# A change to a kernel

A Trainium2 kernel in Tile. Each change is traced through the code before it is run; then its result is given, and at the end why.

## The reference

~~~python
import numpy as np
import jax
import jax.numpy as jnp
def _softmax(x, axis=-1):
    return jax.nn.softmax(x, axis=axis)
def _gelu(x):
    return jax.nn.gelu(x, approximate=True)
def _silu(x):
    return jax.nn.silu(x)
def _sigmoid(x):
    return jax.nn.sigmoid(x)
def _layernorm(x, axis=-1, eps=1e-5):
    m = jnp.mean(x, axis=axis, keepdims=True)
    v = jnp.var(x, axis=axis, keepdims=True)
    return (x - m) / jnp.sqrt(v + eps)
def _scatter_add(tgt, idx, src, axis=0):
    return tgt.at[idx].add(src)
def _segment_sum(src, seg, n):
    return jax.ops.segment_sum(src, seg, n)
kernel_name = 'mk_conv_preact_d2_conv_nchw256_d268d0'
def setup_inputs(seed: int = 0):
    np.random.seed(seed)
    _w = jnp.asarray
    def _rec_inputs():
        import jax
        import jax.numpy as jnp
        _gk = jax.random.key(seed)
        x = 7.22e-05 + 1 * jax.random.normal(jax.random.fold_in(_gk, 1), (32, 256, 32, 32), jnp.float32)
        return x
    x = _rec_inputs()
    def _L0_conv_setup():
        import jax, jax.numpy as jnp
        import numpy as np
        EXP_BITS = 5
        MAN_BITS = 10
        STRIDE = 1
        PAD = 1
        def float_quantize(x, exp_bits=EXP_BITS, man=MAN_BITS):
            emax = 2 ** (exp_bits - 1) - 1
            emin = 1 - emax
            ax = jnp.abs(x)
            e = jnp.floor(jnp.log2(jnp.where(ax > 0, ax, 1.0)))
            e = jnp.clip(e, emin, emax)
            scale = jnp.exp2(e - man)
            q = jnp.round(x / scale) * scale
            maxval = (2.0 - 2.0 ** (-man)) * 2.0 ** emax
            q = jnp.clip(q, -maxval, maxval)
            return jnp.where(ax > 0, q, jnp.zeros_like(x))
        def quant_gemm(a, b):
            return float_quantize(float_quantize(a) @ float_quantize(b))
        def _unfold(x, kh, kw):
            p = jax.lax.conv_general_dilated_patches(x, (kh, kw), (STRIDE, STRIDE), [(PAD, PAD), (PAD, PAD)])
            B, CK, Ho, Wo = p.shape
            a = p.reshape(B, CK, Ho * Wo).transpose(0, 2, 1)
            return (a, Ho, Wo)
        key = jax.random.key(seed)
        k1, k2, k3 = jax.random.split(key, 3)
        B, C, H, W = (32, 256, 32, 32)
        O, K = (256, 3)
        fan_in = C * K * K
        bound = 1.0 / np.sqrt(fan_in)
        x = jax.random.normal(k1, (B, C, H, W), dtype=jnp.float32)
        weight = jax.random.uniform(k2, (O, C, K, K), dtype=jnp.float32, minval=-bound, maxval=bound)
        bias = jax.random.uniform(k3, (O,), dtype=jnp.float32, minval=-bound, maxval=bound)
        return {'x': x, 'weight': weight, 'bias': bias}
    _L0_conv_all = _L0_conv_setup()
    _L0_conv_in = {k: v for k, v in _L0_conv_all.items() if k in ('weight', 'bias', )}
    del _L0_conv_all
    def _L1_conv_setup():
        import jax, jax.numpy as jnp
        import numpy as np
        K = 7
        PAD = 3
        G = 16
        GC = 16
        BN_EPS = 1e-05
        key = jax.random.key(seed)
        ks = jax.random.split(key, 6)
        C = 256
        Cr = C // 4
        O2 = K * K * G
        x = jax.random.normal(ks[0], (4, C, 56, 56), dtype=jnp.float32)
        w1 = jax.random.normal(ks[1], (Cr, C), dtype=jnp.float32) * (1.0 / np.sqrt(C))
        bn_gamma = jnp.ones((Cr,), dtype=jnp.float32)
        bn_beta = jnp.zeros((Cr,), dtype=jnp.float32)
        bn_mean = jax.random.normal(ks[2], (Cr,), dtype=jnp.float32) * 0.1
        bn_var = jax.random.uniform(ks[3], (Cr,), dtype=jnp.float32, minval=0.5, maxval=1.5)
        w2 = jax.random.normal(ks[4], (O2, Cr), dtype=jnp.float32) * (1.0 / np.sqrt(Cr))
        b2 = jnp.zeros((O2,), dtype=jnp.float32)
        return {'x': x, 'w1': w1, 'bn_gamma': bn_gamma, 'bn_beta': bn_beta, 'bn_mean': bn_mean, 'bn_var': bn_var, 'w2': w2, 'b2': b2}
    _L1_conv_all = _L1_conv_setup()
    _L1_conv_in = {k: v for k, v in _L1_conv_all.items() if k in ('w1', 'bn_gamma', 'bn_beta', 'bn_mean', 'bn_var', 'w2', 'b2', )}
    del _L1_conv_all
    return {
        "x": x,
        "L0_conv_weight": _L0_conv_in["weight"],
        "L0_conv_bias": _L0_conv_in["bias"],
        "L1_conv_w1": _L1_conv_in["w1"],
        "L1_conv_bn_gamma": _L1_conv_in["bn_gamma"],
        "L1_conv_bn_beta": _L1_conv_in["bn_beta"],
        "L1_conv_bn_mean": _L1_conv_in["bn_mean"],
        "L1_conv_bn_var": _L1_conv_in["bn_var"],
        "L1_conv_w2": _L1_conv_in["w2"],
        "L1_conv_b2": _L1_conv_in["b2"],
    }
def reference(x, L0_conv_weight, L0_conv_bias, L1_conv_w1, L1_conv_bn_gamma, L1_conv_bn_beta, L1_conv_bn_mean, L1_conv_bn_var, L1_conv_w2, L1_conv_b2):
    import jax
    import jax.numpy as jnp
    def _L0_conv_ref(x, weight, bias):
        import jax, jax.numpy as jnp
        import numpy as np
        EXP_BITS = 5
        MAN_BITS = 10
        STRIDE = 1
        PAD = 1
        def float_quantize(x, exp_bits=EXP_BITS, man=MAN_BITS):
            emax = 2 ** (exp_bits - 1) - 1
            emin = 1 - emax
            ax = jnp.abs(x)
            e = jnp.floor(jnp.log2(jnp.where(ax > 0, ax, 1.0)))
            e = jnp.clip(e, emin, emax)
            scale = jnp.exp2(e - man)
            q = jnp.round(x / scale) * scale
            maxval = (2.0 - 2.0 ** (-man)) * 2.0 ** emax
            q = jnp.clip(q, -maxval, maxval)
            return jnp.where(ax > 0, q, jnp.zeros_like(x))
        def quant_gemm(a, b):
            return float_quantize(float_quantize(a) @ float_quantize(b))
        def _unfold(x, kh, kw):
            p = jax.lax.conv_general_dilated_patches(x, (kh, kw), (STRIDE, STRIDE), [(PAD, PAD), (PAD, PAD)])
            B, CK, Ho, Wo = p.shape
            a = p.reshape(B, CK, Ho * Wo).transpose(0, 2, 1)
            return (a, Ho, Wo)
        B = x.shape[0]
        O, C, kh, kw = weight.shape
        a, Ho, Wo = _unfold(x, kh, kw)
        a2 = a.reshape(B * Ho * Wo, C * kh * kw)
        w2 = weight.reshape(O, -1)
        out = quant_gemm(a2, w2.T) + bias[None, :]
        out = out.reshape(B, Ho * Wo, O).transpose(0, 2, 1)
        return out.reshape(B, O, Ho, Wo)
    def _L1_conv_ref(x, w1, bn_gamma, bn_beta, bn_mean, bn_var, w2, b2):
        import jax, jax.numpy as jnp
        import numpy as np
        K = 7
        PAD = 3
        G = 16
        GC = 16
        BN_EPS = 1e-05
        b, C, H, W = x.shape
        y = jnp.einsum('oc,bchw->bohw', w1, x)
        scale = bn_gamma * jax.lax.rsqrt(bn_var + BN_EPS)
        y = jax.nn.relu(y * scale[None, :, None, None] + (bn_beta - bn_mean * scale)[None, :, None, None])
        w = jnp.einsum('oc,bchw->bohw', w2, y) + b2[None, :, None, None]
        w = w.reshape(b, G, K * K, H, W)
        xp = jnp.pad(x, ((0, 0), (0, 0), (PAD, PAD), (PAD, PAD)))
        patches = jnp.stack([xp[:, :, i:i + H, j:j + W] for i in range(K) for j in range(K)], axis=2)
        patches = patches.reshape(b, G, GC, K * K, H, W)
        out = jnp.einsum('bgkhw,bgckhw->bgchw', w, patches)
        return out.reshape(b, C, H, W)
    def _gn(v, G=32, eps=1e-5):
        B_, C_, H_, W_ = v.shape
        g = v.reshape(B_, G, C_ // G, H_, W_)
        m = jnp.mean(g, axis=(2, 3, 4), keepdims=True)
        s = jnp.var(g, axis=(2, 3, 4), keepdims=True)
        return ((g - m) / jnp.sqrt(s + eps)).reshape(v.shape)
    def _ln_c(v, eps=1e-6):
        m = jnp.mean(v, axis=1, keepdims=True)
        s = jnp.var(v, axis=1, keepdims=True)
        return (v - m) / jnp.sqrt(s + eps)
    def _ln_t(v, eps=1e-5):
        m = jnp.mean(v, axis=-1, keepdims=True)
        s = jnp.var(v, axis=-1, keepdims=True)
        return (v - m) / jnp.sqrt(s + eps)
    def _to_tokens(v):
        B_, C_, H_, W_ = v.shape
        return v.reshape(B_, C_, H_ * W_).transpose(0, 2, 1)
    def _from_tokens(t, like):
        B_, C_, H_, W_ = like.shape
        return t.transpose(0, 2, 1).reshape(B_, C_, H_, W_)
    x = x + _L0_conv_ref(_gn(x), L0_conv_weight, L0_conv_bias)
    x = x + _L1_conv_ref(_gn(x), L1_conv_w1, L1_conv_bn_gamma, L1_conv_bn_beta, L1_conv_bn_mean, L1_conv_bn_var, L1_conv_w2, L1_conv_b2)
    return x
~~~

## The kernel

This version passes the check below.

~~~python
from contextlib import ExitStack
import concourse.bass as bass
import concourse.tile as tile
from concourse import mybir
from concourse.masks import make_identity
from concourse._compat import with_exitstack
F16 = mybir.dt.float16
F32 = mybir.dt.float32
AF = mybir.ActivationFunctionType
ALU = mybir.AluOpType
P = 128
B, C, H, W = 32, 256, 32, 32
N = H * W
NT = 512
RT = NT // W
CH = C // P
K0, PAD0 = 3, 1
K1, PAD1 = 7, 3
TAPS = K1 * K1
CR = 64
G = 16
GC = C // G
GN = 8
GN_EPS = 1e-5
BN_EPS = 1e-5
F16_MAX = 65504.0
XR = 4
M = H // XR
JB = W // XR
WIN = XR + K1 - 1
WB = G * WIN
WPIX = WIN * WB
SW = K1 * G
S = H + 2 * PAD1
T = 4
TW = P // T
PAIR = 3 * GC
PAIRS = G // 2
BANKS = N // NT
WR = 4
WC = 8
NBAND = 3
NPIX = 5
FRONT = -52
LOAD = -56
LEAD = 12
@with_exitstack
def tile_quant_conv_then_involution(
    ctx: ExitStack,
    tc: tile.TileContext,
    x: bass.AP,
    w0: bass.AP,
    bias0: bass.AP,
    w1: bass.AP,
    bn_gamma: bass.AP,
    bn_beta: bass.AP,
    bn_mean: bass.AP,
    bn_var: bass.AP,
    w2: bass.AP,
    b2: bass.AP,
    out: bass.AP,
):
    nc = tc.nc
    PSUM = bass.MemoryType.PSUM
    const = ctx.enter_context(tc.tile_pool(name="const", bufs=1))
    xpool = ctx.enter_context(tc.tile_pool(name="xpool", bufs=5))
    small = ctx.enter_context(tc.tile_pool(name="small", bufs=2))
    work = ctx.enter_context(tc.tile_pool(name="work", bufs=2))
    dram = ctx.enter_context(tc.tile_pool(name="dram", bufs=1, space=bass.MemoryType.DRAM))
    ps_w = ctx.enter_context(tc.tile_pool(name="ps_w", bufs=1, space=PSUM))
    ps_acc = ctx.enter_context(tc.tile_pool(name="ps_acc", bufs=1, space=PSUM))
    ps_c = ctx.enter_context(tc.tile_pool(name="ps_c", bufs=1, space=PSUM))
    ps_m = ctx.enter_context(tc.tile_pool(name="ps_m", bufs=1, space=PSUM))
    def load_x(b):
        xt = xpool.tile([P, CH, N], F32, tag="x", name=f"x_{b}")
        for h in range(CH):
            nc.sync.dma_start(xt[:, h], x[b, h * P : (h + 1) * P])
        return xt
    def rsqrt(v, shape, tag):
        s = small.tile(shape, F32, tag=f"{tag}_s", name=f"{tag}_s")
        nc.scalar.activation(s, v, AF.Sqrt)
        r = small.tile(shape, F32, tag=f"{tag}_r", name=f"{tag}_r")
        nc.vector.reciprocal(r, s)
        t = small.tile(shape, F32, tag=f"{tag}_t", name=f"{tag}_t")
        nc.vector.tensor_mul(t, r, r)
        nc.vector.tensor_mul(t, t, v)
        nc.vector.tensor_scalar(t, t, -0.5, 1.5, ALU.mult, ALU.add)
        o = small.tile(shape, F32, tag=f"{tag}_o", name=f"{tag}_o")
        nc.vector.tensor_mul(o, r, t)
        return o
    x_tiles = {0: load_x(0)}
    avg = const.tile([P, P], F32, name="avg")
    nc.gpsimd.memset(avg, 1.0 / (GN * N))
    avg_g = avg.rearrange("p (g r) -> p g r", r=GN)
    for base, mult, step in ((0, 1, -GN), (GN - 1, -1, GN)):
        nc.gpsimd.affine_select(
            out=avg_g,
            in_=avg_g,
            compare_op=ALU.is_ge,
            fill=0.0,
            base=base,
            pattern=[[step, P // GN], [0, GN]],
            channel_multiplier=mult,
        )
    ident = const.tile([P, P], F32, name="ident")
    make_identity(nc, ident)
    xq = const.tile([P, CH, H, W], F16, name="xq")
    eps = const.tile([P, 1], F32, name="eps")
    nc.gpsimd.memset(eps, GN_EPS)
    three_halves = const.tile([P, 1], F32, name="three_halves")
    nc.gpsimd.memset(three_halves, 1.5)
    y_sb = [const.tile([P, N // 2], F32, name=f"y_{i}") for i in range(2)]
    bands = [const.tile([P, W, G, WIN], F32, name=f"band_{i}") for i in range(NBAND)]
    for t in bands[CH:]:
        nc.gpsimd.memset(t, 0.0)
    pixels = [const.tile([P, 2, PAIRS, PAIR], F32, name=f"pixels_{i}") for i in range(NPIX)]
    for t in pixels:
        nc.gpsimd.memset(t, 0.0)
    w_sb = const.tile([P, 2, S, G, WIN], F32, name="w_sb")
    nc.vector.memset(w_sb, 0.0)
    wd = dram.tile([H, S, K1 + PAD1, WB], F32, name="wd")
    acc = [ps_acc.tile([P, BANKS, W, H // BANKS], F32, name=f"acc_{h}") for h in range(CH)]
    wq = const.tile([P, CH, K0 * K0, C], F16, name="wq")
    for kh in range(CH):
        wf = bands[kh].rearrange("p j g r -> p (j g r)")[:, : K0 * K0 * C].rearrange("p (k c) -> p k c", c=C)
        nc.sync.dma_start(wf, w0[kh * P : (kh + 1) * P])
        nc.vector.tensor_scalar(wq[:, kh], wf, F16_MAX, -F16_MAX, ALU.min, ALU.max)
        nc.gpsimd.memset(bands[kh], 0.0)
    w2_sb = const.tile([P, K1, SW], F32, name="w2_sb")
    for i in range(2):
        nc.sync.dma_start(w2_sb[i * CR : (i + 1) * CR], w2)
    b2_sb = const.tile([P, 2, SW], F32, name="b2_sb")
    for dj in range(K1):
        t, e = divmod(dj, 2)
        nc.sync.dma_start(b2_sb[t * TW : (t + 1) * TW, e], b2[dj].partition_broadcast(TW))
    bias_sb = const.tile([P, CH], F32, name="bias_sb")
    nc.sync.dma_start(bias_sb, bias0.rearrange("(h p) -> p h", p=P))
    w1_sb = const.tile([P, CH, CR], F32, name="w1_sb")
    nc.sync.dma_start(w1_sb, w1.rearrange("(h p) o -> p h o", p=P))
    bn = const.tile([P, 4], F32, name="bn")
    for i, v in enumerate((bn_gamma, bn_beta, bn_mean, bn_var)):
        for r in range(2):
            nc.sync.dma_start(bn[r * CR : (r + 1) * CR, i : i + 1], v.unsqueeze(1))
    bn_ve = const.tile([P, 1], F32, name="bn_ve")
    nc.vector.tensor_scalar(bn_ve, bn[:, 3:4], BN_EPS, None, ALU.add)
    bn_r = rsqrt(bn_ve, [P, 1], "bn")
    bn_scale = const.tile([P, 1], F32, name="bn_scale")
    nc.vector.tensor_mul(bn_scale, bn[:, 0:1], bn_r)
    bn_shift = const.tile([P, 1], F32, name="bn_shift")
    nc.vector.tensor_mul(bn_shift, bn[:, 2:3], bn_scale)
    nc.vector.tensor_sub(bn_shift, bn[:, 1:2], bn_shift)
    zeros = bands[NBAND - 1].rearrange("p j g r -> p (j g r)")
    n = H * S * WPIX // P
    flat = bass.AP(tensor=wd.tensor, offset=wd.offset, ap=[[n, P], [1, n]])
    for i in range(0, n, 4 * W * WB // 5):
        e = min(n, i + 4 * W * WB // 5)
        nc.sync.dma_start(flat[:, i:e], zeros[:, : e - i])
    class GroupNorm:
        def begin(self, parts):
            self.parts = parts
            self.sums = small.tile([P, parts, CH], F32, tag=f"sums_{parts}", name="sums")
        def add_up(self, src, part, h, n0, n1, func, bias=0.0):
            junk = work.tile([P, NT], F32, tag="qb", name="junk", bufs=1).bitcast(F16)
            nc.scalar.activation(
                junk[:, n0:n1], src[:, h, n0:n1], func, bias=bias, accum_out=self.sums[:, part, h : h + 1]
            )
        def group(self):
            pg = ps_m.tile([P, NT], F32, tag="m", name="pg")
            for i in range(self.parts):
                nc.tensor.matmul(
                    pg[:, :CH], avg, self.sums[:, i, :], start=i == 0, stop=i == self.parts - 1
                )
            return pg[:, :CH]
        def means(self):
            self.m = small.tile([P, CH], F32, tag="mean", name="mean")
            nc.scalar.mul(self.m, self.group(), -1.0)
        def squares(self, src):
            self.begin(1)
            for h in range(CH):
                self.add_up(src, 0, h, 0, N, AF.Square, self.m[:, h : h + 1])
        def variances(self):
            pv = self.group()
            self.s = small.tile([P, CH], F32, tag="s", name="s")
            nc.scalar.activation(self.s, pv, AF.Sqrt, bias=eps)
            self.ve = small.tile([P, CH], F32, tag="ve", name="ve")
            nc.scalar.activation(self.ve, pv, AF.Identity, bias=eps)
        def scales(self):
            self.r = small.tile([P, CH], F32, tag="r", name="r")
            nc.vector.reciprocal(self.r, self.s)
        def apply(self, parts):
            t = small.tile([P, CH], F32, tag="t", name="t")
            nc.scalar.activation(t, self.r, AF.Square)
            w = small.tile([P, CH], F32, tag="w", name="w")
            for h in range(CH):
                nc.scalar.mul(w[:, h : h + 1], t[:, h : h + 1], self.ve[:, h : h + 1])
            u = small.tile([P, CH], F32, tag="u", name="u")
            nc.scalar.activation(u, w, AF.Identity, bias=three_halves, scale=-0.5)
            rstd = small.tile([P, CH], F32, tag="rstd", name="rstd")
            off = small.tile([P, CH], F32, tag="off", name="off")
            for h in range(CH):
                one = slice(h, h + 1)
                nc.scalar.mul(rstd[:, one], u[:, one], self.r[:, one])
                nc.scalar.mul(off[:, one], self.m[:, one], rstd[:, one])
                for dst, src in parts:
                    nc.scalar.activation(dst(h), src(h), AF.Identity, bias=off[:, one], scale=rstd[:, one])
    LATER = 1
    CONV = (0, 9, 0, 9)
    def front(b):
        xt = x_tiles[b]
        def stages(n):
            for _ in range(n):
                yield
        gn = GroupNorm()
        gn.begin(1)
        for h in range(CH):
            gn.add_up(xt, 0, h, 0, N, AF.Identity)
        yield from stages(3)
        yield LATER
        gn.means()
        gn.squares(xt)
        yield from stages(2)
        yield LATER
        gn.variances()
        yield
        gn.scales()
        yield from stages(2)
        gn.apply([(lambda h: xq[:, h], lambda h: xt[:, h].rearrange("p (r c) -> p r c", c=W))])
        gn = GroupNorm()
        gn.begin(N // NT)
        units = [(nt, mh) for nt in range(N // NT) for mh in range(CH)]
        for s in range(4 * len(units) + 3):
            u, i = divmod(s, 4)
            if u < len(units):
                nt, mh = units[u]
                if i == 1:
                    pc = ps_c.tile([P, NT], F32, tag="pc", name="pc")
                for n in range(sum(CONV[:i]), sum(CONV[: i + 1])):
                    k = n if n < K0 * K0 else CH * K0 * K0 - 1 - n
                    kh, k = n // (K0 * K0), (k + K0 * K0 // 2) % (K0 * K0)
                    di, dj = k // K0 - PAD0, k % K0 - PAD0
                    r0, r1 = max(nt * RT, -di), min((nt + 1) * RT, H - di)
                    c0, c1 = max(0, -dj), min(W, W - dj)
                    nc.tensor.matmul(
                        pc.rearrange("p (r c) -> p r c", c=W)[:, r0 - nt * RT : r1 - nt * RT, c0:c1],
                        wq[:, kh, k, mh * P : (mh + 1) * P],
                        xq[:, kh, r0 + di : r1 + di, c0 + dj : c1 + dj],
                        start=n == 0,
                        stop=n == CH * K0 * K0 - 1,
                    )
            u, i = divmod(s - 4, 4)
            if 0 <= u < len(units) and i < 3:
                nt, mh = units[u]
                cols = slice(nt * NT, (nt + 1) * NT)
                if i == 0:
                    q = work.tile([P, NT], F16, tag="q", name="q", bufs=1)
                    nc.vector.tensor_scalar(q, pc, F16_MAX, -F16_MAX, ALU.min, ALU.max)
                    qb = work.tile([P, NT], F32, tag="qb", name="qb", bufs=1)
                    nc.scalar.activation(qb, q, AF.Identity, bias=bias_sb[:, mh : mh + 1])
                elif i == 1:
                    nc.vector.tensor_tensor(xt[:, mh, cols], qb, xt[:, mh, cols], ALU.add)
                else:
                    gn.add_up(xt, nt, mh, nt * NT, (nt + 1) * NT, AF.Identity)
            yield
        yield from stages(2)
        yield LATER
        gn.means()
        gn.squares(xt)
        yield from stages(2)
        yield LATER
        gn.variances()
        yield
        gn.scales()
        yield from stages(2)
        xn = work.tile([P, CH, N], F32, tag="xn", name=f"xn_{b}", bufs=1)
        gn.apply(
            [
                (
                    lambda h, q=q: xn[:, h].rearrange("p (m b q j) -> p q m b j", b=JB, q=XR, j=XR)[:, q],
                    lambda h, q=q: xt[:, h].rearrange("p (m q b j) -> p q m b j", q=XR, b=JB, j=XR)[:, q],
                )
                for q in range(XR)
            ]
        )
        yield from stages(3)
        py = ps_m.tile([P, NT], F32, tag="m", name="py")
        for m in range(M):
            for kh in range(CH):
                px = xn[:, kh, m * P : (m + 1) * P].rearrange("p (b q j) -> p q b j", q=XR, j=XR)
                for i in range(2):
                    nc.tensor.matmul(
                        py[i * CR : (i + 1) * CR, m * CR : (m + 1) * CR],
                        w1_sb[:, kh, :],
                        px[:, 2 * i : 2 * i + 2],
                        start=kh == 0,
                        stop=kh == CH - 1,
                    )
        nc.scalar.activation(y_sb[b % 2], py, AF.Relu, bias=bn_shift, scale=bn_scale)
        yield from stages(5)
        for m in range(0, M, 2):
            yield
            pt = ps_m.tile([P, 2, C], F32, tag="m", name="pt")
            for i in range(2):
                for h in range(CH):
                    nc.tensor.transpose(
                        pt[:, i, h * P : (h + 1) * P], xn[:, h, (m + i) * P : (m + i + 1) * P], ident
                    )
            to = pixels[(b * M + m) // 2 % NPIX].rearrange("p i a (v c) -> p (i a) v c", c=GC)
            nc.scalar.copy(to[:, :, ::2], pt.rearrange("p i (a v c) -> p (i a) v c", v=2, c=GC))
            yield
    def weights(b, r0):
        pws = [ps_w.tile([P, 2, 2, SW], F32, tag=f"pw{i}", name=f"pw{i}") for i in range(2)]
        for r in range(2):
            for t in range(T):
                for i in range(2):
                    half = slice(i * CR, (i + 1) * CR)
                    dj = slice(2 * t, min(2 * t + 2, K1))
                    nc.tensor.matmul(
                        pws[i][t * TW : (t + 1) * TW, r, : dj.stop - dj.start],
                        y_sb[b % 2][half, (r0 // 2 + r) * W : (r0 // 2 + r + 1) * W],
                        w2_sb[half, dj],
                        start=True,
                        stop=True,
                    )
        for i in range(2):
            for e in range(2):
                p = P if e == 0 else (K1 // 2) * TW
                to = w_sb[:p, e]
                to = bass.AP(
                    tensor=to.tensor,
                    offset=to.offset + (r0 + 2 * i) * WB + K1 - 1,
                    ap=[to.ap[0], [WB, 2], [WB - 1, K1], [WIN, G]],
                )
                by = "p r (d g) -> p r d g"
                bias = b2_sb[:p, e].unsqueeze(1).to_broadcast([p, 2, SW])
                nc.vector.tensor_tensor(
                    to, pws[i][:p, :, e].rearrange(by, g=G), bias.rearrange(by, g=G), ALU.add
                )
    def scatter(s0, s1):
        for dj in range(K1):
            t, e = divmod(dj, 2)
            to = bass.AP(
                tensor=wd.tensor,
                offset=wd.offset + s0 * S * WPIX + dj * WPIX + (K1 - 1 - dj) * WB,
                ap=[[WPIX, TW], [S * WPIX, s1 - s0], [1, WB]],
            )
            at = w_sb[t * TW : (t + 1) * TW, e, s0 + PAD1 : s1 + PAD1]
            nc.sync.dma_start(to, at.rearrange("p s g r -> p s (g r)"))
    def load_band(b, m):
        band = bands[(b * M + m) % NBAND]
        for jb in range(JB):
            j0, j1 = max(0, jb * XR - PAD1), min(W, jb * XR - PAD1 + WIN)
            first = j0 - (jb * XR - PAD1)
            src = bass.AP(
                tensor=wd.tensor,
                offset=wd.offset + (m * XR * S + jb * XR + PAD1) * WPIX + first * WB,
                ap=[[S * WPIX - 1, XR], [WPIX - WB, XR], [1, (j1 - j0) * WB]],
            )
            p = XR * XR
            nc.gpsimd.dma_start(
                band[jb * p : (jb + 1) * p, j0:j1].rearrange("p j g r -> p (j g r)"), src
            )
    def sums(b, m):
        band = bands[(b * M + m) % NBAND]
        px = pixels[(b * M + m) // 2 % NPIX][:, m % 2]
        top = m * XR - PAD1
        bank_rows = H // BANKS
        for h in range(CH):
            for v in range(2):
                cuts = [top, bank_rows, top + WIN] if v else [top, top + WIN - XR if m else top, bank_rows, top + WIN]
                cuts = sorted({min(max(r, 0), H) for r in cuts if top <= r <= top + WIN})
                for r0, r1 in zip(cuts, cuts[1:]):
                    k = r0 // bank_rows
                    first = max(0, (k * bank_rows - WIN + PAD1) // XR + 1)
                    last = min(M - 1, ((k + 1) * bank_rows - 1 + PAD1) // XR)
                    for t in range(T):
                        a = h * T + t
                        g = 2 * a + v
                        nc.tensor.matmul(
                            acc[h][t * TW : (t + 1) * TW, k, :, r0 - k * bank_rows : r1 - k * bank_rows],
                            px[:, a, v * GC : v * GC + TW],
                            band[:, :, g, r0 - top : r1 - top],
                            start=(m, v) == (first, 0),
                            stop=(m, v) == (last, 1),
                        )
    def finish(b, k):
        xt = x_tiles[b]
        cols = slice(k * NT, (k + 1) * NT)
        for h in range(CH):
            at = xt[:, h, cols].rearrange("p (r c) -> p r c", c=W)
            nc.vector.tensor_tensor(at, acc[h][:, k].rearrange("p c r -> p r c"), at, ALU.add)
        nc.sync.dma_start(out[b].rearrange("(h p) n -> p h n", p=P)[:, :, cols], xt[:, :, cols])
        if k == BANKS - 1:
            x_tiles.pop(b)
    per = 2 * M
    def due(n, lag):
        b, i = divmod(n - lag, per)
        return (b, i) if 0 <= b < B else (None, None)
    with tc.manual_schedule():
        fronts = {}
        for n in range(FRONT, B * per + 2):
            b, i = due(n, FRONT)
            if i == 0:
                fronts[b] = front(b)
            later = list(fronts)
            for part in range(2):
                for b in list(later):
                    got = next(fronts[b], fronts)
                    if got is fronts:
                        fronts.pop(b)
                    if got is not LATER:
                        later.remove(b)
            b, i = due(n, 0)
            if b is not None and i % 2 == 0:
                sums(b, i // 2)
            for k in range(BANKS):
                b, i = due(n, 2 * min(M - 1, ((k + 1) * (H // BANKS) - 1 + PAD1) // XR) + 1)
                if i == 0:
                    finish(b, k)
            b, i = due(n, -LEAD)
            if b is not None and i % 2 == 0:
                weights(b, i // 2 * WR)
            b, i = due(n, -LEAD + 1)
            if b is not None and i % (2 * WC // WR) == 2 * WC // WR - 2:
                r1 = (i // 2 + 1) * WR
                scatter(max(0, r1 - WC - PAD1), r1 - PAD1 if r1 < H else H)
            b, i = due(n, LOAD)
            if i == 0 and b > 0:
                x_tiles[b] = load_x(b)
            b, i = due(n, -2 * NBAND + 1)
            if b is not None and i % 2 == 0:
                load_band(b, i // 2)
_OUT = (B, C, H, W)
def kernel(**inputs):
    import numpy as np
    import concourse.bacc as bacc
    from concourse.bass_utils import run_bass_kernel_spmd
    v = {name: np.asarray(a) for name, a in inputs.items()}
    w2 = v["L1_conv_w2"].reshape(G, K1, K1, CR).transpose(3, 2, 1, 0).reshape(CR, K1, K1 * G)
    b2 = v["L1_conv_b2"].reshape(G, K1, K1).transpose(2, 1, 0).reshape(K1, K1 * G)
    laid_out = {
        "x": v["x"].reshape(B, C, N),
        "w0": v["L0_conv_weight"].transpose(1, 2, 3, 0).reshape(C, K0 * K0, C),
        "bias0": v["L0_conv_bias"],
        "w1": v["L1_conv_w1"].T,
        "bn_gamma": v["L1_conv_bn_gamma"],
        "bn_beta": v["L1_conv_bn_beta"],
        "bn_mean": v["L1_conv_bn_mean"],
        "bn_var": v["L1_conv_bn_var"],
        "w2": w2,
        "b2": b2,
    }
    nc = bacc.Bacc("TRN2", target_bir_lowering=False, num_devices=1)
    arrays, args = {}, []
    for name, a in laid_out.items():
        a = np.ascontiguousarray(a)
        arrays[f"in_{name}"] = a
        args.append(nc.dram_tensor(f"in_{name}", a.shape, mybir.dt.from_np(a.dtype), kind="ExternalInput").ap())
    args.append(nc.dram_tensor("out_0", (B, C, N), F32, kind="ExternalOutput").ap())
    with tile.TileContext(nc) as tc:
        tile_quant_conv_then_involution(tc, *args)
    r = run_bass_kernel_spmd(nc, [arrays], core_ids=[0])
    return r.results[0]["out_0"].reshape(_OUT)
~~~

## The check

Each version is built for the chip and then run in the instruction-level simulator with its race detector on. The run must end, and the outputs must be finite and agree with the reference within bounds. A version can fail by a data race, a semaphore race, a deadlock, NaN or inf, wrong values, a read of memory that it has not written, or a refusal by the build. The simulator fills memory that was never written with NaN and refuses most reads of bytes that still belong to an earlier tile. Tile gives a tile its slot at its first write; tiles of one tag take their slots in the order in which the code first writes them, while other ready work may be reordered; a deadlock over slots is found when the kernel is built.

## Change 1, to the kernel above

~~~diff
--- before.py
+++ after.py
@@ -39,11 +39,12 @@
 BANKS = N // NT
 WR = 4
 WC = 8
-NBAND = 3
-NPIX = 5
-FRONT = -52
-LOAD = -56
-LEAD = 12
+NBAND = 4
+NPIX = 6
+RING = 24
+FRONT = -58
+LOAD = -62
+LEAD = 16
 @with_exitstack
 def tile_quant_conv_then_involution(
     ctx: ExitStack,
@@ -116,7 +117,7 @@
     pixels = [const.tile([P, 2, PAIRS, PAIR], F32, name=f"pixels_{i}") for i in range(NPIX)]
     for t in pixels:
         nc.gpsimd.memset(t, 0.0)
-    w_sb = const.tile([P, 2, S, G, WIN], F32, name="w_sb")
+    w_sb = const.tile([P, 2, RING, G, WIN], F32, name="w_sb")
     nc.vector.memset(w_sb, 0.0)
     wd = dram.tile([H, S, K1 + PAD1, WB], F32, name="wd")
     acc = [ps_acc.tile([P, BANKS, W, H // BANKS], F32, name=f"acc_{h}") for h in range(CH)]
@@ -149,12 +150,14 @@
     bn_shift = const.tile([P, 1], F32, name="bn_shift")
     nc.vector.tensor_mul(bn_shift, bn[:, 2:3], bn_scale)
     nc.vector.tensor_sub(bn_shift, bn[:, 1:2], bn_shift)
-    zeros = bands[NBAND - 1].rearrange("p j g r -> p (j g r)")
-    n = H * S * WPIX // P
-    flat = bass.AP(tensor=wd.tensor, offset=wd.offset, ap=[[n, P], [1, n]])
-    for i in range(0, n, 4 * W * WB // 5):
-        e = min(n, i + 4 * W * WB // 5)
-        nc.sync.dma_start(flat[:, i:e], zeros[:, : e - i])
+    zeros = bands[NBAND - 1][:, :PAD1].rearrange("p j g r -> p (j g r)")
+    for col, cols, slot in ((0, S, K1), (PAD1, PAD1, 0)):
+        to = bass.AP(
+            tensor=wd.tensor,
+            offset=wd.offset + col * WPIX + slot * WB,
+            ap=[[S * WPIX, H], [WPIX, cols], [1, PAD1 * WB]],
+        )
+        nc.sync.dma_start(to, zeros[:H].unsqueeze(1).to_broadcast([H, cols, PAD1 * WB]))
     class GroupNorm:
         def begin(self, parts):
             self.parts = parts
@@ -187,7 +190,7 @@
         def scales(self):
             self.r = small.tile([P, CH], F32, tag="r", name="r")
             nc.vector.reciprocal(self.r, self.s)
-        def apply(self, parts):
+        def finish(self):
             t = small.tile([P, CH], F32, tag="t", name="t")
             nc.scalar.activation(t, self.r, AF.Square)
             w = small.tile([P, CH], F32, tag="w", name="w")
@@ -195,14 +198,16 @@
                 nc.scalar.mul(w[:, h : h + 1], t[:, h : h + 1], self.ve[:, h : h + 1])
             u = small.tile([P, CH], F32, tag="u", name="u")
             nc.scalar.activation(u, w, AF.Identity, bias=three_halves, scale=-0.5)
-            rstd = small.tile([P, CH], F32, tag="rstd", name="rstd")
-            off = small.tile([P, CH], F32, tag="off", name="off")
+            self.rstd = small.tile([P, CH], F32, tag="rstd", name="rstd")
+            self.off = small.tile([P, CH], F32, tag="off", name="off")
             for h in range(CH):
                 one = slice(h, h + 1)
-                nc.scalar.mul(rstd[:, one], u[:, one], self.r[:, one])
-                nc.scalar.mul(off[:, one], self.m[:, one], rstd[:, one])
-                for dst, src in parts:
-                    nc.scalar.activation(dst(h), src(h), AF.Identity, bias=off[:, one], scale=rstd[:, one])
+                nc.scalar.mul(self.rstd[:, one], u[:, one], self.r[:, one])
+                nc.scalar.mul(self.off[:, one], self.m[:, one], self.rstd[:, one])
+        def apply(self, h, parts):
+            one = slice(h, h + 1)
+            for dst, src in parts:
+                nc.scalar.activation(dst, src, AF.Identity, bias=self.off[:, one], scale=self.rstd[:, one])
     LATER = 1
     CONV = (0, 9, 0, 9)
     def front(b):
@@ -214,17 +219,21 @@
         gn.begin(1)
         for h in range(CH):
             gn.add_up(xt, 0, h, 0, N, AF.Identity)
-        yield from stages(3)
+            yield
+        yield
         yield LATER
         gn.means()
         gn.squares(xt)
-        yield from stages(2)
+        yield from stages(3)
         yield LATER
         gn.variances()
         yield
         gn.scales()
-        yield from stages(2)
-        gn.apply([(lambda h: xq[:, h], lambda h: xt[:, h].rearrange("p (r c) -> p r c", c=W))])
+        yield
+        gn.finish()
+        for h in range(CH):
+            yield
+            gn.apply(h, [(xq[:, h], xt[:, h].rearrange("p (r c) -> p r c", c=W))])
         gn = GroupNorm()
         gn.begin(N // NT)
         units = [(nt, mh) for nt in range(N // NT) for mh in range(CH)]
@@ -271,17 +280,14 @@
         yield
         gn.scales()
         yield from stages(2)
+        gn.finish()
         xn = work.tile([P, CH, N], F32, tag="xn", name=f"xn_{b}", bufs=1)
-        gn.apply(
-            [
-                (
-                    lambda h, q=q: xn[:, h].rearrange("p (m b q j) -> p q m b j", b=JB, q=XR, j=XR)[:, q],
-                    lambda h, q=q: xt[:, h].rearrange("p (m q b j) -> p q m b j", q=XR, b=JB, j=XR)[:, q],
-                )
-                for q in range(XR)
-            ]
-        )
-        yield from stages(3)
+        for h in range(CH):
+            yield
+            to = xn[:, h].rearrange("p (m b q j) -> p q m b j", b=JB, q=XR, j=XR)
+            at = xt[:, h].rearrange("p (m q b j) -> p q m b j", q=XR, b=JB, j=XR)
+            gn.apply(h, [(to[:, q], at[:, q]) for q in range(XR)])
+        yield from stages(2)
         py = ps_m.tile([P, NT], F32, tag="m", name="py")
         for m in range(M):
             for kh in range(CH):
@@ -324,27 +330,57 @@
         for i in range(2):
             for e in range(2):
                 p = P if e == 0 else (K1 // 2) * TW
-                to = w_sb[:p, e]
+                for r, rows, d0, d1, at in ring_pieces(b, r0 + 2 * i):
+                    to = w_sb[:p, e]
+                    to = bass.AP(
+                        tensor=to.tensor,
+                        offset=to.offset + at * WB + K1 - 1 - d0,
+                        ap=[to.ap[0], [WB, rows], [WB - 1, d1 - d0], [WIN, G]],
+                    )
+                    nc.vector.tensor_tensor(
+                        to,
+                        pws[i][:p, r : r + rows, e, d0 * G : d1 * G].rearrange("p r (d g) -> p r d g", g=G),
+                        b2_sb[:p, e, d0 * G : d1 * G]
+                        .unsqueeze(1)
+                        .to_broadcast([p, rows, (d1 - d0) * G])
+                        .rearrange("p r (d g) -> p r d g", g=G),
+                        ALU.add,
+                    )
+    def ring_pieces(b, r0):
+        def place(r, d):
+            s = r0 + r + d - PAD1
+            return (b * H + s) % RING if 0 <= s < H else None
+        def together(d):
+            return place(0, d) is not None and place(1, d) == place(0, d) + 1
+        pieces = []
+        for rows, ok in (
+            ((0, 2), together),
+            ((0, 1), lambda d: place(0, d) is not None and not together(d)),
+            ((1, 1), lambda d: place(1, d) is not None and not together(d)),
+        ):
+            d = 0
+            while d < K1:
+                d0 = d
+                while d < K1 and ok(d) and place(rows[0], d) == place(rows[0], d0) + d - d0:
+                    d += 1
+                if d > d0:
+                    pieces.append((*rows, d0, d, place(rows[0], d0)))
+                else:
+                    d += 1
+        return pieces
+    def scatter(b, s0, s1):
+        cut = s0 + -(b * H + s0) % RING
+        for f, l in ((s0, min(cut, s1)), (max(s0, cut), s1)) if s0 < cut < s1 else ((s0, s1),):
+            at = (b * H + f) % RING
+            for dj in range(K1):
+                t, e = divmod(dj, 2)
                 to = bass.AP(
-                    tensor=to.tensor,
-                    offset=to.offset + (r0 + 2 * i) * WB + K1 - 1,
-                    ap=[to.ap[0], [WB, 2], [WB - 1, K1], [WIN, G]],
+                    tensor=wd.tensor,
+                    offset=wd.offset + f * S * WPIX + dj * WPIX + (K1 - 1 - dj) * WB,
+                    ap=[[WPIX, TW], [S * WPIX, l - f], [1, WB]],
                 )
-                by = "p r (d g) -> p r d g"
-                bias = b2_sb[:p, e].unsqueeze(1).to_broadcast([p, 2, SW])
-                nc.vector.tensor_tensor(
-                    to, pws[i][:p, :, e].rearrange(by, g=G), bias.rearrange(by, g=G), ALU.add
-                )
-    def scatter(s0, s1):
-        for dj in range(K1):
-            t, e = divmod(dj, 2)
-            to = bass.AP(
-                tensor=wd.tensor,
-                offset=wd.offset + s0 * S * WPIX + dj * WPIX + (K1 - 1 - dj) * WB,
-                ap=[[WPIX, TW], [S * WPIX, s1 - s0], [1, WB]],
-            )
-            at = w_sb[t * TW : (t + 1) * TW, e, s0 + PAD1 : s1 + PAD1]
-            nc.sync.dma_start(to, at.rearrange("p s g r -> p s (g r)"))
+                rows = w_sb[t * TW : (t + 1) * TW, e, at : at + l - f]
+                nc.sync.dma_start(to, rows.rearrange("p s g r -> p s (g r)"))
     def load_band(b, m):
         band = bands[(b * M + m) % NBAND]
         for jb in range(JB):
@@ -422,7 +458,7 @@
             b, i = due(n, -LEAD + 1)
             if b is not None and i % (2 * WC // WR) == 2 * WC // WR - 2:
                 r1 = (i // 2 + 1) * WR
-                scatter(max(0, r1 - WC - PAD1), r1 - PAD1 if r1 < H else H)
+                scatter(b, max(0, r1 - WC - PAD1), r1 - PAD1 if r1 < H else H)
             b, i = due(n, LOAD)
             if i == 0 and b > 0:
                 x_tiles[b] = load_x(b)
~~~

### Trace

1. The diff, hunk by hunk.
- Constants: bands 3→4, pixels 5→6, `RING = 24`, FRONT -52→-58, LOAD -56→-62, LEAD 12→16.
- `w_sb`: 38 rows become 24.
- Zero fill of DRAM tile `wd`: whole-tile fill replaced by two strided DMAs.
- `GroupNorm`: `apply` splits into `finish` and a per-half `apply`; `rstd` and `off` live across ticks.
- `front`: the yields after the first sums are partly moved between them, with extra yields after the first `squares` and around `xq` and `xn`.
- `weights`, `ring_pieces`, `scatter(b, ...)`: `w_sb` is addressed modulo 24.

2. SBUF sum, bytes per partition. Bands 4×20480 = 81920; pixels 6×3072 = 18432; `w_sb` 30720; `y_sb` 4096; `xq` 4096; x 5×8192 = 40960; `xn` 8192; q and qb 3072; `wq` 9216; `w2_sb` 3136; `b2_sb` 896; avg, ident and `w1_sb` 1536; small constants 224; small pool 15 tags×2×32 = 960. The total is 207456. The Trainium skill gives about 208 KiB usable, so about 5,400 bytes remain. PSUM is unchanged: 2+4+1+1 = 8 banks.

3. Front timeline. Sums run at ticks 0 and 1, means and squares at 3, variances at 6, scales at 7, `finish` at 8, `xq` halves at 9 and 10. Step s falls on tick 10+s, so s=18 is tick 28. Means follow at 31, variances at 33, scales at 34, `finish` at 36, `xn` halves at 37 and 38, `py` at 40, pixel pairs at 46, 48, 50, 52. A new front starts every `per` = 16 ticks.

4. Can slots deadlock? `qb` (bufs=1) is held over ticks 14→15, 18→19, 22→23, 26→27, which are 14→15, 2→3, 6→7, 10→11 modulo 16. `junk` falls at 0, 1, 3, 4, 8, 12, 15. Those at 3 and 15 come after `yield LATER`, so in part 2, behind the part 1 add that reads `qb`. `pc` is held over 11..26 and the next front starts at 27. `xn` is last read at 52 and next written at 53. `sums_1` has at most two live (15→17, 16→19); `rstd` and `off` live 8→10 and 36→38. The tags have room.

5. Is `xq` overwritten under the convolution? The next front writes half 0 at tick 25 and half 1 at 26. The last kh=0 read is s=13 (tick 23), and the last kh=1 read is s=15 (tick 25). Both writes follow.

6. Other rings. x of b+5 loads at 16b+18, after `finish(b, 1)` at 16b+15. y is written at 16b-18 and first used at 16b-16. Pixel pair p is written at 16b-12+2p; the slot's former pair was last read at 16b+4p-22, and at p=3 this is -6 against -10. Bands load at 16b+2m-7, after the former reader at 16b+2m-8.

7. `w_sb` ring. Row s sits at (32b+s)%24; a piece starts at `at * WB + K1 - 1 - d0` and steps `WB - 1`, which lands d on row at+d-d0, inner 6-d, as before. Scatters at 16b-13, -9, -5, -1 cover rows 0-4, 5-12, 13-20, 21-31; at most 14 rows are live. The split at `cut` keeps each DMA inside 24 rows. Do stale edge entries matter, since a reused row is not cleared? At s<3 or s>28 they stand for output rows outside 0..31, and `min(max(r, 0), H)` in `sums` leaves them out. Inner 7..9 are never written non-zero.

8. Zero fill of `wd`, layout [32 rows, 38 columns, 10 slots, 160]. The new DMAs clear slots 7..9 of all columns, and slots 0..2 of columns 3..5. `scatter` for dj writes slot 6-dj at columns dj..dj+31. So slot 6 (dj=0) is written only at columns 0..31; slot 6 of columns 32..37 is neither cleared nor scattered. The question is whether `load_band` reads such a place.

9. `load_band` starts at column 4jb+3, slot `first`, with `[S * WPIX - 1, XR]` for q and `[WPIX - WB, XR]` for the column step c. First trip, jb=0, first=3: for c=0,1,2 the start minus q elements falls into (3,2), (4,1), (5,0), which the second zero DMA covers; c=3 falls into (5,9), covered by the first.

10. Middle trip, jb=3, first=0, c=3: column 18 less 3 slots is (17,7); q elements back is the tail of (17,6). dj=0 writes it for output column 17, and its tail is the zero inner 7..9. This closes by `ap=[[WPIX, TW], ...]`.

11. Last trip, jb=7: j0=25, first=0, base column 31. At c=3 the address is 34·10·WB - 3·WB = 337·WB, that is column 33, slot 7. Then q=1..3 elements back is the tail of (33,6). dj=0 reaches only column 31; the zero DMAs give (33,7..9) and columns 3..5. Nobody writes (33,6). The removed loop over `flat` used to cover it.

12. Consequence. `load_band(0, 0)` already copies those never-written elements into `band[7*16 + 4q + 3, 25, 0, 0..q-1]`. At m=0 these inner positions are output rows -3..-1, cut off. At m=1, top=1, `sums` reads inner 0..2 of group 0 as rows 1..3; a NaN there would reach the accumulator. No later write cleans the place, since each scatter repeats the same columns.

13. Zero source legality: `zeros[:H].unsqueeze(1).to_broadcast` reads `bands[3]`, memset by the loop over `bands[CH:]`; a repeated DMA source is allowed by the Trainium skill's DMA page.

14. Forecast: slots, rings and space hold. The certain fault is the partial zero fill: the very first band load reads DRAM elements at column 33, slot 6, that nothing writes, on every schedule. It should be met as a read of unwritten memory, with NaN in the output as the sequel if it were let through.

Verdict before the run: it reads memory that it has not written, or goes out of bounds (chance of passing: 5 in 100).

### Result

The version produced NaN or inf.

~~~text
NonfiniteError: wd_120 has 6 nan elements, 0.033482142857142856%
~~~

## Trying a fix

Step 11 found it. The message's 6 NaN elements are q=1..3 giving 1+2+3 at jb=7, c=3; its percentage implies 17920 elements, which is 16 partitions times 7 columns of 160. A repair must clear slot 6 of column 33 in `wd`, which no `scatter` writes.

~~~diff
--- before.py
+++ after.py
@@ -152,5 +152,5 @@
     nc.vector.tensor_sub(bn_shift, bn[:, 1:2], bn_shift)
     zeros = bands[NBAND - 1][:, :PAD1].rearrange("p j g r -> p (j g r)")
-    for col, cols, slot in ((0, S, K1), (PAD1, PAD1, 0)):
+    for col, cols, slot in ((0, S, K1), (PAD1, PAD1, 0), (W, PAD1, K1 - 1)):
         to = bass.AP(
             tensor=wd.tensor,
~~~

The third fill clears slots 6..8 of columns 32..34 in every row, including the tail of (33,6). `scatter` never writes these slots there, so the zeros last. They overlap the first fill with equal values, and Tile orders the two. SBUF and PSUM totals stay as they are. The other band reads at jb=0 and jb=7 land on scattered or cleared slots. What remains is a fault in the ring schedule that the NaN hid, which looks unlikely. Chance of passing: 89 in 100.

The patched version passed the check.

The pass confirms that clearing slot 6 of column 33 closes the hole, and the run met no second fault; the patched version was not run on a chip. The patch cures the fault and keeps the strip-wise fill. It costs a third DMA, which clears slots 7 and 8 of columns 32..34 a second time and so waits for the first fill. Slot 6 of columns 32 and 34 is cleared too, though no band load reads it. The code shows no other place to mend.

## Why change 1 failed

The rule that every element of `wd` that is read must be written first comes from the check. Before the change the loop over `flat` zeroed the whole of `wd`, so a band load could start a few elements before a scattered slot anywhere. By the code a chip would be harmed too (not run): from m=1 the elements multiply pixels into output rows, so any nonzero leftover gives wrong values.

The trace in hindsight. The forecast was right in cause and place, and step 11 decided it. Its failure class was off: step 14 expected the fault to "be met as a read of unwritten memory, with NaN in the output as the sequel"; the run stopped with `NonfiniteError` naming `wd_120`, so NaN in the read source was itself the reported failure. Steps 8, 11 and 12 hold against the code. The pass of the patched version settles the doubts on slots, space and the `w_sb` ring for the simulator.

To carry over. When a whole-buffer zero fill is cut to chosen strips, walk each read pattern, its first and last trips above all and including any elements before a row start, against the union of all writes.
